# A change to a kernel

A Trainium2 kernel in raw Bass. Each change is traced through the code before it is run; then its result is given, and at the end why.

## The inputs

From the reference program:

~~~python
kernel_name = 'mk_conv_attn_hybrid_d2_conv_nchw128_r4_6133c3'
~~~

The reference program's inputs, by name, type and shape:

~~~text
x: float32 [16, 32, 56, 56]
L0_conv_w2: float32 [32, 32, 1, 3]
L0_conv_p6w: float32 [1, 32, 7, 1]
L0_conv_w7: float32 [32, 1, 1, 5]
L0_conv_w8: float32 [32, 1, 5, 5]
L0_conv_p9w: float32 [1, 1, 7, 32]
L1_attn_Wq: float32 [32, 32]
L1_attn_bq: float32 [32]
L1_attn_Wk: float32 [32, 32]
L1_attn_bk: float32 [32]
L1_attn_Wv: float32 [32, 32]
L1_attn_bv: float32 [32]
L1_ffn_router_w: float32 [32, 8]
L1_ffn_router_b: float32 [8]
L1_ffn_expert_w: float32 [8, 32, 32]
L1_ffn_expert_b: float32 [8, 32]
~~~

## The kernel

This version passes the check below. Parts that the changes do not touch are left out, as marked.

~~~python
import math
from contextlib import ExitStack
from typing import NamedTuple
import numpy as np
import concourse.bass as bass
from concourse import mybir
F32 = mybir.dt.float32
F16 = mybir.dt.float16
ALU = mybir.AluOpType
ACT = mybir.ActivationFunctionType
AX = mybir.AxisListType
N, C, H, W = 16, 32, 56, 56
P = 128
G = P // C
NG = N // G
T = H * W
TILE = 448
NT = T // TILE
# ... lines 19 to 24 left out
XW, XTOP, XLEFT = W + 6, 4, 6
XLEN = (H + 2 * XTOP) * XW + 12
XS_LEN = XLEN - 2 * (G - 1)
YW, YTOP, YLEFT = W + 4, 3, 2
YLEN = (H + 2 * YTOP) * YW + 8
YS_LEN = (H + YTOP) * YW + 4
GR = 2 * XW
ORDER_0, ORDER = 15, 55
ORDER_F = 29
class Ahead(NamedTuple):
# ... lines 35 to 44 left out
    w_in: object
    w_zero: object
# ... lines 47 to 57 left out
def newton_rsqrt(link, eng, r, v, t):
    link(eng.tensor_tensor(t, r, r, ALU.mult))
    link(eng.tensor_tensor(t, t, v, ALU.mult))
    link(eng.tensor_scalar(t, t, -0.5, 1.5, ALU.mult, ALU.add))
    return link(eng.tensor_tensor(r, r, t, ALU.mult))
# ... lines 63 to 81 left out
def finish_tensors(nc, ctx):
    def sb(name, shape, dt=F32):
        return ctx.enter_context(nc.sbuf_tensor("fi_" + name, shape, dt))
    def sem(name):
        return ctx.enter_context(nc.semaphore("fi_" + name))
    return Ahead(sb("ident", [P, P]), sb("ident16", [P, P], F16), sb("rev", [P, E]), sb("wv", [P, C + 1]),
                 sb("wv0", [P, C + 1]), sb("wz", [P, WZ]), sb("wz0", [P, WZ]), sb("wz16", [P, WZ], F16),
                 sb("SUMS", [P, 2, NC * P]), sb("RES", [P, 2, NC, C]), sem("w_in"), sem("w_zero"), sem("w_step"),
                 sem("w_ready"), [sem(f"sums_in{b}") for b in range(2)], [sem(f"res_in{b}") for b in range(2)])
def prepare(nc, x, wts, scr):
    with ExitStack() as ctx:
# ... lines 93 to 96 left out
        def sem(name):
            return ctx.enter_context(nc.semaphore(name))
# ... lines 99 to 116 left out
        Xp = sb("Xp", [P, XLEN])
        T2 = sb("T2", [P, YLEN])
        TT = sb("TT", [P, 2, 4 * G, P])
        stacks = sb("stacks", [P, G * XS_LEN])
        XS = stacks[:].rearrange("p (n l) -> p n l", n=G)
        stacks2 = sb("stacks2", [P, G * YS_LEN])
        T2S = stacks2[:].rearrange("p (n l) -> p n l", n=G)
        XI = T2[:, 0:T]
# ... lines 125 to 128 left out
        TK, XH = sb("TK", [P, NC, C]), sb("XH", [P, NC, C])
        YU, KS = sb("YU", [P, NC * P], F16), sb("KS", [P, T], F16)
        first = token_places(TK[:], XH[:], YU[:], KS[:])
        own = [first]
# ... lines 133 to 137 left out
                                    v[:, NC * C:NC * C + NC * P // 2].bitcast(F16),
                                    v[:, NC * C + NC * P // 2:size].bitcast(F16)))
        stats = sb("stats", [P, NT, 6])
        mv = sb("mv", [P, 2])
        var, rs, tmp1 = sb("var", [P, 1]), sb("rs", [P, 1]), sb("tmp1", [P, 1])
        gsb, gT = sb("gsb", [P, G * P]), sb("gT", [P, G * P])
        adder = sb("adder", [P, P])
        lhs10 = sb("lhs10", [P, 2, G, C])
        lsum, lvar, lrs, ltmp = (sb(n, [P, NC]) for n in ("lsum", "lvar", "lrs", "ltmp"))
        psA = ps("psA", [P, 2, 512])
        psT = ps("psT", [P, 2, 512])
        psG = ps("psG", [P, 512])
        psQ = ps("psQ", [P, 3, 512])
        names = ("w_in w_zero w_dve w_pe x_in xi_used t2_zero xp_ready xs_in stat_var stat_std conv3_full conv5_full "
                 "q_full t2_ready t2s_in t_full t_free gram_done lhs10_ready x1_ready tok_out tk_in tm_cen tm_sq tm_var "
                 "tm_std taps_done gram_out gram_sum xh_ready y_high res_ready res_out val_ready val_out y16_ready k_full ks_ready ks_out u_hi "
                 "u_ready us_out order")
        (w_in, w_zero, w_dve, w_pe, x_in, xi_used, t2_zero, xp_ready, xs_in, stat_var, stat_std, conv3_full, conv5_full,
         q_full, t2_ready, t2s_in, t_full, t_free, gram_done, lhs10_ready, x1_ready, tok_out, tk_in, tm_cen, tm_sq,
         tm_var, tm_std, taps_done, gram_out, gram_sum, xh_ready, y_high, res_ready, res_out, val_ready, val_out, y16_ready, k_full, ks_ready, ks_out,
         u_hi, u_ready, us_out, order) = map(sem, names.split())
        block = ctx.enter_context(nc.Block())
        x_g = x.rearrange("(g n) c h w -> g (n c) (h w)", n=G)
        tok_g = scr["tokens"].rearrange("(g n) p f -> g p n f", n=G)
        def image(name, r):
            return scr[name][bass.ds(r, 1)].rearrange("a p f -> (a p) f")
# ... lines 164 to 176 stand in the diff
        def yrows(ap, row, col, rows=TR):
            a = row * YW + col
            return ap[..., a:a + rows * YW].rearrange("p (r w) -> p r w", w=YW)[:, :, 0:W]
        @block.sync
        def _(sp):
            def load(g):
                sp.dma_start(XI, x_g[bass.ds(g, 1)].rearrange("a p t -> (a p) t")).then_inc(x_in, 16)
            load(0)
            for dst, name in ((ident, "ident"), (ident16, "ident16"), (eye4, "eye4"), (w8s, "w8s"), (w8e, "w8e"),
                              (w7e, "w7e")):
                sp.dma_start(dst[:], wts[name]).then_inc(w_in, 16)
            sp.dma_start(p6[:], wts["p6"]).then_inc(w_in, 16)
            sp.dma_start(p9[:].rearrange("p a c -> p (a c)"), wts["p9"]).then_inc(w_in, 16)
            sp.wait_ge(w_zero, 1)
            sp.dma_start(lhs2[0:C, 0, :], wts["w2t"][0]).then_inc(w_in, 16)
            sp.dma_start(lhs2[C:2 * C, 0, :], wts["w2t"][2]).then_inc(w_in, 16)
            sp.dma_start(lhs2[0:C, 1, :], wts["w2t"][1]).then_inc(w_in, 16)
            sp.dma_start(wqk[1:C, :, :], wts["wqk"][1:C, :].rearrange("p (a c) -> p a c", a=2)).then_inc(w_in, 16)
            sp.dma_start(wqk[0:1, :, :], wts["bqk"].rearrange("p (a c) -> p a c", a=2)).then_inc(w_in, 16)
            sp.dma_start(wqk0[1:C, :, :], wts["wqk"][0:1, :].broadcast_to([C - 1, 2 * C]).rearrange(
# ... lines 197 to 203 stand in the diff
                sp.wait_ge(val_ready, r + 1)
                sp.dma_start(image("val", r), z.XH.rearrange("p k c -> p (k c)")).then_inc(val_out, 16)
                if n + 1 < G and not alone:
                    if n == 0:
# ... lines 208 to 256 stand in the diff
                    for n in range(G):
                        last = nc.tensor.matmul(psA[C * n:C * n + C, i % 2, 0:TILE], lhs2[:, j, :],
                                                xrows(XS[:, n], XTOP + TR * i, XLEFT - 1 + j),
                                                start=(j == 0), stop=(j == 1))
# ... lines 261 to 289 stand in the diff
                            w, v = lhs8[:, j, :], xrows(XS[:, n], TR * i + 2 * j, 2)
                        else:
                            w, v = lhs10[:, j - 5, n, :], yrows(T2S[:, n], TR * i + YTOP * (6 - j), YLEFT)
                        last = nc.tensor.matmul(o, w, v, start=(j == 0), stop=(j == 6))
                    if j == 6:
                        last.then_inc(conv5_full, 1)
                    if j < len(beside):
                        part, *args = beside[j]
                        part(*args)
            def turn_output(g):
                pe.wait_ge(x1_ready, g * NT + NT)
                for k in range(NT):
                    u = G * NT + k
                    pe.wait_ge(t_free, g * TSETS + u - 1)
                    for q in range(min(G, NC - G * k)):
                        a = (G * k + q) * P
                        last = nc.tensor.transpose(psT[:, u % 2, q * P:(q + 1) * P], X1[:, a:a + P], ident[:])
                    last.then_inc(t_full, 1)
            def turn_keys(m, n, s, z=first):
                if s == 0:
                    pe.wait_ge(y16_ready, m * G + n + 1)
                if s == 0 and z is not first:
# ... lines 312 to 319 left out
            def queries(m, n, i, z=first):
# ... lines 321 to 324 left out
                nc.tensor.matmul(psQ[:, (KSETS + i) % 3, 0:TILE], mstack[:], z.KS[:, i * TILE:(i + 1) * TILE],
                                 start=True, stop=True).then_inc(q_full, 1)
            def step(g, new, old, more):
                m = g - 1
                def keys_of(n):
                    return [(turn_keys, m, n, s) for s in range(KSETS)] if old else []
                def queries_of(n):
                    return [(queries, m, n, i) for i in range(NT)] if old else []
                def run(parts):
                    for part, *args in parts:
                        part(*args)
                if not new:
                    for n in range(G):
                        for s in range(KSETS):
                            turn_keys(m, n, s, own[n])
# ... lines 340 to 368 stand in the diff
                    turn_output(g)
# ... lines 370 to 376 stand in the diff
                act.wait_ge(conv3_full, g * NT + i + 1)
                nc.scalar.activation(yrows(T2[:], YTOP + TR * i, YLEFT),
# ... lines 379 to 397 stand in the diff
                if n >= 1 and z is first:
                    act.wait_ge(us_out, m * G * 16 + n * 16)
                act.wait_ge(xh_ready, m * G + n + 1)
                for s in (0, 2):
                    nc.scalar.activation(z.Y16[:, :, s, :], z.XH, ACT.Copy).then_inc(y_high, 1)
            def keys(m, n, z=first):
                for s in range(KSETS):
                    a = 8 * s * P
                    w = min(8 * P, T - a)
                    act.wait_ge(k_full, (m * G + n) * KSETS + s + 1)
                    nc.scalar.activation(z.KS[:, a:a + w], psQ[:, s % 3].bitcast(F16)[:, 0:w], ACT.Copy).then_inc(ks_ready, 1)
            def query_high(m, n, tiles=range(NT), z=first):
                for i in tiles:
                    act.wait_ge(q_full, (m * G + n) * NT + i + 1)
                    nc.scalar.activation(z.US[:, i * TILE:(i + 1) * TILE], psQ[:, (KSETS + i) % 3, 0:TILE],
                                         ACT.Copy).then_inc(u_hi, 1)
            def step(g, new, old, more):
                m = g - 1
                if old and not new:
# ... lines 417 to 422 stand in the diff
                            high_parts(m, n, own[n])
                        if n >= 1:
                            query_high(m, n - 1, z=own[n - 1])
                    return
                if old:
# ... lines 428 to 477 stand in the diff
                if new:
                    act.wait_ge(conv5_full, g * NT + NT)
                    tm4 = TM.rearrange("p (n k c) -> p n k c", n=G, k=NC)
                    for k in range(NT):
                        u = G * NT + k
                        q = min(G, NC - G * k)
                        act.wait_ge(t_full, g * TSETS + u + 1)
                        v = psT[:, u % 2, 0:q * P].rearrange("p (q n c) -> p n q c", n=G, c=C)
                        nc.scalar.activation(TK[:, G * k:G * k + q, :], v[:, 0], ACT.Copy)
                        nc.scalar.activation(tm4[:, 1:G, G * k:G * k + q, :], v[:, 1:G], ACT.Copy).then_inc(t_free, 1)
                if old:
                    act.wait_ge(ks_out, m * G * 16 + G * 16)
# ... lines 490 to 496 stand in the diff
                if old:
                    for n in range(G):
# ... lines 499 to 505 stand in the diff
            base = [0]
            def mark(ins):
                done[0] += 1
                return ins.then_inc(order, 1)
            def settled():
                dve.wait_ge(order, base[0] + done[0])
            def link(ins):
                mark(ins)
                settled()
            nc.vector.memset(lhs2[:], 0.0)
            nc.vector.memset(wqk[:], 0.0)
            nc.vector.memset(wqk0[:], 0.0).then_inc(w_zero, 1)
            nc.vector.memset(Xp[:], 0.0)
            nc.vector.memset(X1[:, T:NC * P], 0.0)
            nc.vector.memset(lhs10[:], 0.0).then_inc(w_zero, 1)
            dve.wait_ge(w_zero, 2)
            dve.wait_ge(w_in, 16 * NW)
# ... lines 523 to 535 left out
            last.then_inc(w_dve, 1)
            dve.wait_ge(w_pe, 1)
            link(nc.vector.tensor_scalar(mfull[:], psG[:, 0:P], 1.0 / math.sqrt(C), None, ALU.mult))
# ... lines 539 to 543 left out
            nc.vector.memset(tmp1[:], 0.0).then_inc(w_dve, 1)
            x3 = X1[:, 0:T].rearrange("p (r w) -> p r w", w=W)
            xi3 = XI.rearrange("p (r w) -> p r w", w=W)
            def statistics(g):
                dve.wait_ge(x_in, g * 16 + 16)
# ... lines 549 to 553 left out
                nc.vector.tensor_scalar(var[:], mv[:, 1:2], GN_EPS, None, ALU.add).then_inc(stat_var, 1)
            def normalise(g):
                dve.wait_ge(stat_std, g + 1)
                link(nc.vector.reciprocal(rs[:], rs[:]))
                newton_rsqrt(link, nc.vector, rs[:], var[:], tmp1[:])
                nc.vector.tensor_scalar(xrows(Xp[:], XTOP, XLEFT, H), xi3, mv[:, 0:1], rs[:],
                                        ALU.subtract, ALU.mult).then_inc(xp_ready, 1)
            def taps5(rows):
                for i in rows:
                    link(nc.vector.scalar_tensor_tensor(out=x3, in0=xrows(Xp[:], 2 * i, 10, H), scalar=w8e[:, i:i + 1],
                                                        in1=x3, op0=ALU.mult, op1=ALU.add))
            def per_token(a):
                return a[:].unsqueeze(2).broadcast_to([P, NC, C])
            def token_norm(m, n, fill, z=first):
                r = m * G + n
                if n == 0 or z is not first:
                    dve.wait_ge(t_free, m * TSETS + TSETS)
                else:
                    dve.wait_ge(tk_in, m * (G - 1) * 16 + n * 16)
                link(nc.vector.tensor_reduce(lsum[:], z.TK, AX.X, ALU.add))
                link(nc.vector.tensor_scalar(lsum[:], lsum[:], 1.0 / C, None, ALU.mult))
                if n >= 1 and z is first:
                    dve.wait_ge(val_out, m * G * 16 + n * 16)
                nc.vector.tensor_tensor(z.XH, z.TK, per_token(lsum), ALU.subtract).then_inc(tm_cen, 1)
                if fill:
                    taps5(fill)
                dve.wait_ge(tm_sq, r + 1)
                link(nc.vector.tensor_reduce(lvar[:], z.SQ, AX.X, ALU.add))
                nc.vector.tensor_scalar(lvar[:], lvar[:], 1.0 / C, LN_EPS, ALU.mult, ALU.add).then_inc(tm_var, 1)
                dve.wait_ge(tm_std, r + 1)
                link(nc.vector.reciprocal(lrs[:], lrs[:]))
                newton_rsqrt(link, nc.vector, lrs[:], lvar[:], ltmp[:])
                nc.vector.tensor_tensor(z.XH, z.XH, per_token(lrs), ALU.mult).then_inc(xh_ready, 1)
                dve.wait_ge(xh_ready, r + 1)
                dve.wait_ge(y_high, r * 2 + 1)
                link(nc.vector.tensor_tensor(z.Y16[:, :, 1, :], z.XH, z.Y16[:, :, 0, :], ALU.subtract))
                link(nc.vector.tensor_copy(z.Y16[:, :, 3, :], z.Y16[:, :, 1, :]))
                dve.wait_ge(y_high, r * 2 + 2)
                nc.vector.memset(z.Y16[:, :, :, 0:1], 1.0).then_inc(y16_ready, 1)
                dve.wait_ge(res_ready, r + 1)
                nc.vector.memset(z.XH[:, :, 0:1], 1.0).then_inc(val_ready, 1)
            def query_low(m, n, z=first):
# ... lines 596 to 599 left out
            def taps_row(rows):
                for i in rows:
                    last = nc.vector.scalar_tensor_tensor(out=x3, in0=yrows(T2[:], YTOP, i, H), scalar=w7e[:, i:i + 1],
# ... lines 603 to 607 left out
            def mixing(g):
                dve.wait_ge(gram_done, g * 2 * G + 2 * G)
                nc.vector.tensor_copy(gsb[:], psG[:]).then_inc(gram_out, 1)
# ... lines 611 to 613 left out
                for s in range(G):
                    for i, t in ((0, s), (1, G - 1 - s)):
                        if i == 0 or s < G - 1:
                            v = psT[C * s:C * s + C, 1 - i].rearrange("p (n s c) -> p s n c", n=G, s=G)[:, t]
                            last = nc.vector.tensor_tensor(lhs10[C * s:C * s + C, i], v, p69[C * s:C * s + C, i].unsqueeze(
                                1).broadcast_to([C, G, C]), ALU.mult)
                last.then_inc(lhs10_ready, 1)
            def step(g, new, old, more):
                m = g - 1
                if old:
                    base[0] = FIRST + (g - 1) * ORDER if new else base[0] + done[0]
                done[0] = 0
                def add(tiles):
                    for i in tiles:
                        dve.wait_ge(conv5_full, g * NT + i + 1)
                        v = X1[:, i * TILE:(i + 1) * TILE]
                        nc.vector.tensor_tensor(v, psA[:, (NT + i) % 2, 0:TILE], v, ALU.add).then_inc(x1_ready, 1)
                if old and not new:
                    for n in range(G + 1):
                        if n < G:
                            token_norm(m, n, (), own[n])
# ... lines 635 to 642 stand in the diff
                        dve.wait_ge(t_full, g * TSETS)
                    nc.vector.scalar_tensor_tensor(out=x3, in0=xrows(Xp[:], 0, 10, H), scalar=w8e[:, 0:1], in1=xi3,
                                                   op0=ALU.mult, op1=ALU.add).then_inc(xi_used, 1)
                    dve.wait_ge(xi_used, g + 1)
                    inside, end = YTOP * YW + YLEFT, (YTOP + H - 1) * YW + YLEFT + W
                    nc.vector.memset(T2[:, 0:inside], 0.0)
                    nc.vector.memset(T2[:, inside + W:inside + W + (H - 1) * YW].rearrange(
# ... lines 650 to 658 stand in the diff
                    dve.wait_ge(t2_ready, g * NT + NT)
                    taps_row((0, 1))
                if old:
                    query_low(m, 1)
                    token_norm(m, 2, ())
                if new:
                    mixing(g)
                    taps_row((2, 3, 4))
                    dve.wait_ge(taps_done, g + 1)
# ... lines 668 to 670 left out
                if new:
                    add((1,))
                if old:
                    token_norm(m, 3, ())
                if new:
                    add((2,))
                    if more:
                        statistics(g + 1)
                    add((3,))
                    if more:
                        normalise(g + 1)
                    add((4,))
                if old:
                    query_low(m, 3)
                if new:
                    add((5, 6))
                if old:
                    dve.wait_ge(val_out, m * G * 16 + G * 16)
                if more:
                    assert done[0] == (ORDER if old else ORDER_0), done[0]
            statistics(0)
# ... lines 692 to 698 stand in the diff
            return ctx.enter_context(nc.sbuf_tensor("at_" + name, shape, dt))
        def ps(name, shape, dt=F32):
            return ctx.enter_context(nc.psum_tensor("at_" + name, shape, dt))
        def sem(name):
            return ctx.enter_context(nc.semaphore("at_" + name))
        B = 3
        HALF = P // 2
        NF = NC - 1
        TF = NF * P
        QUADS = NF // G
        STEPS = NT * QUADS + 1
        SU = 2 * STEPS
        XPAIRS = 2 * STEPS
        AHEAD = 6
        PRS = 6
        LOADS = 6
        KS, US, UH = sb("KS", [P, B, T], F16), sb("US", [P, B, T], F16), sb("UH", [P, B, T], F16)
# ... lines 716 to 728 left out
        k_in = [sem(f"k_in{b}") for b in range(B)]
        names = "c_in s_full p_ready p_used v_full x_full x_done negm_ready mrow_ready m_in o_ready order"
        (c_in, s_full, p_ready, p_used, v_full, x_full, x_done, negm_ready, mrow_ready, m_in, o_ready,
         order) = map(sem, names.split())
        o_out = [sem(f"o_out{b}") for b in range(B)]
# ... lines 734 to 736 left out
        def place(m, pair):
# ... lines 738 to 742 left out
        def pairs_of(n, s):
            m, first = (n + 1, 2 * (s + AHEAD)) if s + AHEAD < STEPS else (n + 2, 2 * (s + AHEAD - STEPS))
            return [(m, first), (m, first + 1)] if m < N else []
# ... lines 746 to 748 left out
        def _(sp):
# ... lines 750 to 764 left out
            def store(n):
                sp.wait_ge(o_ready, n * NT + NT)
                sp.dma_start(scr["sums"][n], O[:, n % B]).then_inc(o_out[n % B], 16)
            def finish_weights():
                sp.wait_ge(fin.w_zero, 1)
                sp.dma_start(fin.ident[:], wts["ident"]).then_inc(fin.w_in, 16)
                sp.dma_start(fin.ident16[:], wts["ident16"]).then_inc(fin.w_in, 16)
                sp.dma_start(fin.rev[:], wts["rev"]).then_inc(fin.w_in, 16)
                for dst, dst0, w, b, n in ((fin.wv, fin.wv0, "Wv", "bv", C), (fin.wz, fin.wz0, "wz", "bz", WZ)):
                    for s in range(G):
                        sp.dma_start(dst[C * s + 1:C * s + C, 0:n], wts[w][1:C, :]).then_inc(fin.w_in, 16)
                        sp.dma_start(dst[C * s:C * s + 1, 0:n], wts[b]).then_inc(fin.w_in, 16)
                        sp.dma_start(dst0[C * s + 1:C * s + C, 0:n], wts[w][0:1, :].broadcast_to([C - 1, n])).then_inc(
                            fin.w_in, 16)
# ... lines 779 to 787 left out
            for n in range(N):
# ... lines 789 to 793 left out
                store(n)
# ... lines 795 to 800 left out
        def _(pe):
# ... lines 802 to 818 left out
            def maxima(m, pair):
                b, at = m % B, place(m, pair)
# ... lines 821 to 918 left out
        def _(pool):
            for t in (fin.wv, fin.wv0, fin.wz, fin.wz0):
                nc.gpsimd.memset(t[:], 0.0)
            nc.gpsimd.memset(fin.SUMS[:, :, T:NC * P], 1.0).then_inc(fin.w_zero, 1)
            pool.wait_ge(fin.w_zero, 1)
            pool.wait_ge(fin.w_in, 16 * FI_LOADS)
# ... lines 925 to 935 left out
        def _(dve):
            def maxima(m, pair):
                at = place(m, pair)
# ... lines 939 to 946 left out
            def max_parts(m):
                dve.wait_ge(x_done, place(m, XPAIRS - 1) + 2)
# ... lines 949 to 963 left out
            def step(n, s):
                pairs = pairs_of(n, s)
                if turns(n, s):
                    max_parts(n + 1)
                    dve.wait_ge(negm_ready, 2 * n + 4)
                if pairs:
                    maxima(*pairs[0])
                if turns(n, s):
                    max_halves(n + 1)
                if pairs:
                    maxima(*pairs[1])
            for pair in range(XPAIRS):
                maxima(0, pair)
            for s in range(STEPS - AHEAD, STEPS):
                step(-1, s)
            for n in range(N):
                for s in range(STEPS):
                    step(n, s)
def finish(nc, scr, out, fin):
    with ExitStack() as ctx:
# ... lines 984 to 987 left out
        def sem(name):
            return ctx.enter_context(nc.semaphore("fi_" + name))
# ... lines 990 to 1001 left out
        XH, SQ = sb("XH", [P, NC, C]), sb("SQ", [P, NC, C])
# ... lines 1003 to 1014 left out
        (o_full, o_done, t1_ready, t1_cen, t1_sq, t1_var, t1_std, xh_ready, z_high, z16_ready, k_full, zs_ready,
         l_full, lg_ready, gap_ready, gap_exp, gates_ready, e_full, we_ready, half_folded, folded, set_done, out_ready,
         order) = map(sem, names.split())
        out_done = [sem(f"out_done{b}") for b in range(2)]
# ... lines 1019 to 1023 left out
        def steps(eng, step):
            for n in range(FIRST):
                step(n, n % TURN, n // 2)
            with eng.Fori(0, (N - TURN) // TURN) as i:
                for n in range(FIRST, FIRST + TURN):
                    step(i * TURN + n, n % TURN, i * 2 + n // 2)
            for n in range(N - 1, N + 1):
                step(n, n % TURN, n // 2)
# ... lines 1032 to 1034 left out
        def _(sp):
# ... lines 1036 to 1044 left out
            def store(n, b):
                o = out[bass.ds(n, 1)].rearrange("a c h w -> (a c) (h w)")
                full = QSETS - 1
                sp.wait_ge(out_ready, n + 1)
                for q in range(G):
                    sp.dma_start(o[:, 0:full * G * P].rearrange("c (k q p) -> c k q p", q=G, p=P)[:, :, q],
                                 OUT[C * q:C * q + C, b, 0:full * P].rearrange("c (k p) -> c k p", p=P)).then_inc(
                                     out_done[b], 16)
                sp.dma_start(o[:, full * G * P:T], OUT[0:C, b, full * P:full * P + LAST]).then_inc(out_done[b], 16)
            def step(n, c, r):
                b = c % 2
                if beyond(n, 0) and (not isinstance(n, int) or n + 1 < N):
                    load(n + 1, 1 - b)
                if beyond(n, 1):
                    store(n - 2, b)
            steps(sp, step)
            store(N - 1, 1)
# ... lines 1062 to 1064 left out
        def _(pe):
# ... lines 1066 to 1113 left out
            def step(n, c, r):
                b = c % 2
                m, mb, mc = n - 1, 1 - b, (c - 1) % TURN
                old = beyond(n, 0)
                new = not isinstance(n, int) or n < N
                more = not isinstance(n, int) or n + 1 < N
                if more:
                    project(n + 1, mb, r + b, (0,))
                if old:
                    experts(m, mb, (2, 3, 4))
                if more:
                    project(n + 1, mb, r + b, (1,))
                if old:
                    experts(m, mb, (5, 6))
                if new:
                    pe.wait_ge(z16_ready, n + 1)
                    pe.wait_ge(z_high, n * 2 + 2)
                for s in range(KSETS):
                    if new:
                        turn_tokens(n, s)
                    if old:
                        experts(m, mb, (s + 7,))
                if new:
                    router(n, b)
                if old:
                    experts(m, mb, (11, 12))
                if new:
                    experts(n, b, (0, 1))
                if old:
                    sums(m, mc)
            pe.wait_ge(fin.w_ready, 1)
            project(0, 0, 0, (0, 1))
            steps(pe, step)
        @block.scalar
        def _(act):
# ... lines 1149 to 1155 left out
            def step(n, c, r):
                b = c % 2
                if not isinstance(n, int) or n < N:
                    act.wait_ge(t1_cen, n + 1)
                    nc.scalar.activation(SQ[:], XH[:], ACT.Square).then_inc(t1_sq, 1)
                    act.wait_ge(t1_var, n + 1)
                    nc.scalar.activation(lrs[:], lvar[:], ACT.Sqrt).then_inc(t1_std, 1)
                if beyond(n, 1):
                    to_image(n - 2, b, r - 1)
                if not isinstance(n, int) or n < N:
                    act.wait_ge(xh_ready, n + 1)
                    if beyond(n, 0):
                        act.wait_ge(k_full, n * KSETS)
                    for s in (0, 2):
                        nc.scalar.activation(Z16[:, :, s, :], XH[:], ACT.Copy).then_inc(z_high, 1)
                    for s in range(KSETS):
                        a = 8 * s * P
                        w = min(8 * P, TP - a)
                        act.wait_ge(k_full, n * KSETS + s + 1)
                        if s == 0 and beyond(n, 1):
                            act.wait_ge(e_full, n * NU - NU)
                        nc.scalar.activation(ZS[:, b, a:a + w], psK[:, s % 2, 0:w], ACT.Copy).then_inc(zs_ready, 1)
                    act.wait_ge(l_full, n + 1)
                    nc.scalar.activation(LG[:].rearrange("p k e -> p (k e)"), psL, ACT.Copy).then_inc(lg_ready, 1)
                    act.wait_ge(gap_ready, n + 1)
                    nc.scalar.activation(g2[:], gap[:], ACT.Exp).then_inc(gap_exp, 1)
            steps(act, step)
            to_image(N - 1, 1, (N - 1) // 2)
        @block.gpsimd
        def _(pool):
# ... lines 1186 to 1193 left out
            def step(n, c, r):
                b = c % 2
                if beyond(n, 0):
                    for s in range(QSETS + 1):
                        if s < QSETS:
                            pool.wait_ge(we_ready, n * NU - NU + min(2 * s + 2, NU))
                            fold(s, E // 2).then_inc(half_folded, 1)
                        if s >= 1:
                            pool.wait_ge(half_folded, n * QSETS - QSETS + s)
                            fold(s - 1, E // 4).then_inc(folded, 1)
                if not isinstance(n, int) or n + 1 < N:
                    residual(n + 1, (c + 1) % TURN, r + b)
            residual(0, 0, 0)
            steps(pool, step)
        @block.vector
        def _(dve):
# ... lines 1210 to 1244 left out
            def step(n, c, r):
                b = c % 2
                new = not isinstance(n, int) or n < N
                m, mb = (n - 1, 1 - b) if beyond(n, 0) else (None, None)
                if not new:
# ... lines 1250 to 1319 left out
            steps(dve, step)
# ... lines 1321 to 1355 left out
~~~

## The check

Each version is built for the chip and then run in the instruction-level simulator with its race detector on. The run must end, and the outputs must be finite and agree with the reference within bounds. A version can fail by a data race, a semaphore race, a deadlock, NaN or inf, wrong values, a read of memory that it has not written, or a refusal by the build. The simulator fills memory that was never written with NaN and refuses most reads of bytes that still belong to an earlier tile.

## Change 1, to the kernel above

~~~diff
--- before.py
+++ after.py
@@ -164,13 +164,14 @@
         NW = 14
         KSETS = 4
         TSETS = G * NT + NT
-        HALVES = (range(0, 4), range(4, NT))
-        def steps(eng, step):
-            step(0, True, False, True)
-            with eng.Fori(0, NG - 2) as i:
-                step(i + 1, True, True, True)
-            step(NG - 1, True, True, False)
-            step(NG, False, True, False)
+        HALVES = (range(0, 3), range(3, NT))
+        XS_CUT, YS_CUT = 32 * XW, 23 * YW
+        STRIPS = 16 * G * G
+        def steps(step):
+            for g in range(NG + 1):
+                step(g, g < NG, g >= 1, g + 1 < NG)
+        def turned_set(n, h, k):
+            return G * len(HALVES[0]) * h + n * len(HALVES[h]) + k - HALVES[h][0]
         def xrows(ap, row, col, rows=TR):
             a = row * XW + col
             return ap[..., a:a + rows * XW].rearrange("p (r w) -> p r w", w=XW)[:, :, 0:W]
@@ -197,7 +198,23 @@
                 "p (a c) -> p a c", a=2)).then_inc(w_in, 16)
             def load_tokens(r):
                 sp.dma_start(TK[:].rearrange("p k c -> p (k c)"), image("tokens", r)).then_inc(tk_in, 16)
+            def fill_stacks(g, h):
+                a, z = (0, XS_CUT) if h == 0 else (XS_CUT, XS_LEN)
+                for n in range(G):
+                    for s in range(G):
+                        sp.dma_start(XS[C * s:C * s + C, n, a:z],
+                                     Xp[C * n:C * n + C, 2 * s + a:2 * s + z]).then_inc(xs_in, 16)
+            def fill_stacks2(g, h):
+                a, z = (0, YS_CUT) if h == 0 else (YS_CUT, YS_LEN)
+                sp.wait_ge(t2_ready, g * NT + (3 if h == 0 else NT))
+                for n in range(G):
+                    for s in range(G):
+                        sp.dma_start(T2S[C * s:C * s + C, n, a:z],
+                                     T2[C * n:C * n + C, YW * s + a:YW * s + z]).then_inc(t2s_in, 16)
             def store(m, n, z=first, alone=False):
+                store_tokens(m, n, z, alone)
+                store_stacks(m, n, z)
+            def store_tokens(m, n, z=first, alone=False):
                 r = m * G + n
                 sp.wait_ge(res_ready, r + 1)
                 sp.dma_start(image("res", r), z.TK.rearrange("p k c -> p (k c)")).then_inc(res_out, 16)
@@ -208,49 +225,54 @@
                         sp.wait_ge(tok_out, m * 16 + 16)
                     sp.wait_ge(res_out, m * G * 16 + (n + 1) * 16)
                     load_tokens(r + 1)
+            def store_stacks(m, n, z=first):
+                r = m * G + n
                 sp.wait_ge(ks_ready, m * G * KSETS + (n + 1) * KSETS)
                 sp.dma_start(image("ks", r), z.KS).then_inc(ks_out, 16)
                 sp.wait_ge(u_ready, m * G * NT + (n + 1) * NT)
                 sp.dma_start(image("us", r), z.US).then_inc(us_out, 16)
             def step(g, new, old, more):
                 m = g - 1
-                if new:
-                    sp.wait_ge(xp_ready, g + 1)
-                    if old:
-                        sp.wait_ge(conv5_full, g * NT)
-                    for n in range(G):
-                        for s in range(G):
-                            sp.dma_start(XS[C * s:C * s + C, n, :],
-                                         Xp[C * n:C * n + C, 2 * s:2 * s + XS_LEN]).then_inc(xs_in, 16)
                 if old and not new:
                     for n in range(G):
                         store(m, n, own[n], True)
                     return
                 if old:
+                    sp.wait_ge(conv5_full, g * NT)
+                    fill_stacks(g, 1)
+                    sp.wait_ge(tok_out, m * 16 + 16)
+                    fill_stacks2(g, 0)
                     store(m, 0)
-                if new:
-                    sp.wait_ge(t2_ready, g * NT + NT)
-                    if old:
-                        sp.wait_ge(tok_out, m * 16 + 16)
-                    for n in range(G):
-                        for s in range(G):
-                            sp.dma_start(T2S[C * s:C * s + C, n, :],
-                                         T2[C * n:C * n + C, YW * s:YW * s + YS_LEN]).then_inc(t2s_in, 16)
+                else:
+                    sp.wait_ge(xp_ready, 1)
+                    fill_stacks(0, 0)
+                    fill_stacks(0, 1)
+                    fill_stacks2(0, 0)
+                fill_stacks2(g, 1)
                 if old:
                     store(m, 1)
-                    store(m, 2)
+                    store_tokens(m, 2)
                 if more:
                     sp.wait_ge(taps_done, g + 1)
-                    sp.wait_ge(t2s_in, g * 16 * G * G + 16 * G * G)
+                    sp.wait_ge(t2s_in, (g + 1) * 2 * STRIPS)
                     load(g + 1)
                 if old:
-                    store(m, 3)
-            steps(sp, step)
+                    store_stacks(m, 2)
+                    store_tokens(m, 3)
+                if more:
+                    sp.wait_ge(xp_ready, g + 2)
+                    sp.wait_ge(conv5_full, g * NT + 4)
+                    fill_stacks(g + 1, 0)
+                if old:
+                    store_stacks(m, 3)
+            steps(step)
             for done in (res_out, val_out, ks_out, us_out):
                 sp.wait_ge(done, N * 16)
         @block.tensor
         def _(pe):
             def conv3(g, i):
+                if i in (0, 3):
+                    pe.wait_ge(xs_in, (2 * g + 1 + i // 3) * STRIPS)
                 if i >= 2:
                     pe.wait_ge(t2_ready, g * NT + i - 1)
                 for j in range(2):
@@ -261,29 +283,29 @@
                 last.then_inc(conv3_full, 1)
             def turn_stack(g, n, h):
                 for k in HALVES[h]:
-                    u = n * NT + k
+                    u = turned_set(n, h, k)
                     if u >= 2:
                         pe.wait_ge(t_free, g * TSETS + u - 1)
                     for q in range(G):
                         a = (XTOP + 2 * (G * k + q)) * XW
                         last = nc.tensor.transpose(psT[0:GR, u % 2, q * P:(q + 1) * P], XS[:, n, a:a + GR], ident[:])
                     last.then_inc(t_full, 1)
-            def correlate(g, n, h, beside=()):
-                pe.wait_ge(t_free, g * TSETS + n * NT + HALVES[h][-1] + 1)
+            def correlate(g, n, h):
+                place = (h * G + n) % 2
+                pe.wait_ge(t_free, g * TSETS + turned_set(n, h, HALVES[h][-1]) + 1)
                 for i in range(G * len(HALVES[h])):
                     q = i % G
-                    last = nc.tensor.matmul(psG[C * q:C * q + C, n * P:(n + 1) * P], TT[0:GR, h, i, 0:C],
-                                            TT[0:GR, h, i, :], start=(h == 0 and i < G),
+                    last = nc.tensor.matmul(psG[C * q:C * q + C, n * P:(n + 1) * P], TT[0:GR, place, i, 0:C],
+                                            TT[0:GR, place, i, :], start=(h == 0 and i < G),
                                             stop=(h == 1 and i >= G * (len(HALVES[h]) - 1)))
                     if i == G * len(HALVES[h]) - 1:
                         last.then_inc(gram_done, 1)
-                    if i % G == G - 1 and i // G < len(beside):
-                        part, *args = beside[i // G]
-                        part(*args)
             def conv5(g, i, beside=()):
                 if i >= 2:
                     pe.wait_ge(x1_ready, g * NT + i - 1)
                 for j in range(7):
+                    if j == 5 and i in (0, 2):
+                        pe.wait_ge(t2s_in, (2 * g + 1 + i // 2) * STRIPS)
                     for n in range(G):
                         o = psA[C * n:C * n + C, (NT + i) % 2, 0:TILE]
                         if j < 5:
@@ -340,29 +362,26 @@
                         for i in range(NT):
                             queries(m, n, i, own[n])
                     return
-                run(keys_of(0))
-                run(queries_of(0))
+                for h in range(2):
+                    keys, queries_in = keys_of(h), queries_of(h)
+                    for i in ((0, 1, 2), (3, 4, 5, 6))[h]:
+                        conv3(g, i)
+                    turn_stack(g, 0, h)
+                    turn_stack(g, 1, h)
+                    correlate(g, 0, h)
+                    turn_stack(g, 2, h)
+                    correlate(g, 1, h)
+                    run(keys)
+                    turn_stack(g, 3, h)
+                    correlate(g, 2, h)
+                    run(queries_in[0:4])
+                    correlate(g, 3, h)
+                    run(queries_in[4:7])
                 if new:
-                    pe.wait_ge(xs_in, g * 16 * G * G + 16 * G * G)
-                    for i in range(NT):
-                        conv3(g, i)
-                    between = {(0, 1): keys_of(1), (1, 0): queries_of(1)[0:4], (1, 1): queries_of(1)[4:7],
-                               }
-                    turn_stack(g, 0, 0)
-                    turn_stack(g, 0, 1)
-                    for n in range(G):
-                        for h in range(2):
-                            part = between.get((n, h), [])
-                            inside = len(HALVES[h])
-                            correlate(g, n, h, part[0:inside])
-                            run(part[inside:])
-                            if n + 1 < G:
-                                turn_stack(g, n + 1, h)
                     for i in range(2):
                         pe.wait_ge(gram_out, g * 2 + i + 1)
                         nc.tensor.matmul(psT[:, i], adder[:], (gsb, gT)[i][:], start=True, stop=True).then_inc(gram_sum, 1)
                     pe.wait_ge(lhs10_ready, g + 1)
-                    pe.wait_ge(t2s_in, g * 16 * G * G + 16 * G * G)
                     between = {0: keys_of(2), 1: queries_of(2), 4: keys_of(3), 5: queries_of(3)}
                     for i in range(NT):
                         conv5(g, i, between.get(i, ()))
@@ -370,7 +389,7 @@
             pe.wait_ge(w_dve, 1)
             nc.tensor.matmul(psG[:, 0:P], wqkT4[:, 0], wqkT4[:, 1], start=True, stop=True).then_inc(w_pe, 1)
             pe.wait_ge(w_dve, 2)
-            steps(pe, step)
+            steps(step)
         @block.scalar
         def _(act):
             def to_t2(g, i):
@@ -379,19 +398,21 @@
                                      psA[:, i % 2, 0:TILE].rearrange("p (r w) -> p r w", w=W),
                                      ACT.Copy).then_inc(t2_ready, 1)
             def turned(g, n, h):
-                if n >= 1:
-                    act.wait_ge(gram_done, g * 2 * G + 2 * n + h - 1)
+                place = (h * G + n) % 2
+                if h * G + n >= 2:
+                    act.wait_ge(gram_done, g * 2 * G + h * G + n - 1)
                 for k in HALVES[h]:
-                    u = n * NT + k
+                    u = turned_set(n, h, k)
                     a = G * (k - HALVES[h][0])
                     act.wait_ge(t_full, g * TSETS + u + 1)
-                    nc.scalar.activation(TT[0:GR, h, a:a + G, :], psT[0:GR, u % 2].rearrange("p (q s) -> p q s", q=G),
+                    nc.scalar.activation(TT[0:GR, place, a:a + G, :], psT[0:GR, u % 2].rearrange("p (q s) -> p q s", q=G),
                                          ACT.Copy).then_inc(t_free, 1)
             def squares(m, n, z=first):
                 if n >= 1 and z is first:
                     act.wait_ge(ks_out, m * G * 16 + n * 16)
                 act.wait_ge(tm_cen, m * G + n + 1)
                 nc.scalar.activation(z.SQ, z.XH, ACT.Square).then_inc(tm_sq, 1)
+            def deviations(m, n):
                 act.wait_ge(tm_var, m * G + n + 1)
                 nc.scalar.activation(lrs[:], lvar[:], ACT.Sqrt).then_inc(tm_std, 1)
             def high_parts(m, n, z=first):
@@ -417,6 +438,7 @@
                     for n in range(G + 1):
                         if n < G:
                             squares(m, n, own[n])
+                            deviations(m, n)
                         if n >= 1:
                             keys(m, n - 1, own[n - 1])
                         if n < G:
@@ -428,50 +450,37 @@
                     act.wait_ge(t_free, g * TSETS)
                     act.dma_start(tok_g[bass.ds(m, 1), :, 1:G].rearrange("a p n f -> (a p) n f"),
                                   TM.rearrange("p (n f) -> p n f", n=G)[:, 1:G]).then_inc(tok_out, 16)
-                    squares(m, 0)
-                    high_parts(m, 0)
-                    keys(m, 0)
-                    query_high(m, 0)
-                if new:
-                    act.wait_ge(t2_zero, g + 1)
-                    for i in range(NT):
+                act.wait_ge(t2_zero, g + 1)
+                for h in range(2):
+                    for i in ((0, 1, 2), (3, 4, 5, 6))[h]:
                         to_t2(g, i)
-                if new:
-                    turned(g, 0, 0)
-                    turned(g, 0, 1)
-                if old:
-                    squares(m, 1)
-                if new:
-                    turned(g, 1, 0)
-                if old:
-                    high_parts(m, 1)
-                if old:
-                    keys(m, 1)
-                if new:
-                    turned(g, 1, 1)
-                if old:
-                    query_high(m, 1, range(0, 4))
-                if new:
-                    turned(g, 2, 0)
-                if old:
-                    query_high(m, 1, range(4, NT))
-                if new:
-                    turned(g, 2, 1)
+                    if old:
+                        squares(m, h)
+                    turned(g, 0, h)
+                    if old:
+                        deviations(m, h)
+                    turned(g, 1, h)
+                    turned(g, 2, h)
+                    if old:
+                        high_parts(m, h)
+                        keys(m, h)
+                    turned(g, 3, h)
+                    if old:
+                        query_high(m, h)
                 if old:
                     squares(m, 2)
-                if new:
-                    turned(g, 3, 0)
-                    turned(g, 3, 1)
-                if old:
+                    deviations(m, 2)
                     high_parts(m, 2)
                     keys(m, 2)
                     query_high(m, 2)
                     squares(m, 3)
+                    deviations(m, 3)
                     high_parts(m, 3)
-                    keys(m, 3)
                 if more:
                     act.wait_ge(stat_var, g + 2)
                     nc.scalar.activation(rs[:], var[:], ACT.Sqrt).then_inc(stat_std, 1)
+                if old:
+                    keys(m, 3)
                 if old:
                     query_high(m, 3)
                     act.wait_ge(res_out, m * G * 16 + G * 16)
@@ -490,7 +499,7 @@
                     act.wait_ge(us_out, m * G * 16 + G * 16)
             act.wait_ge(stat_var, 1)
             nc.scalar.activation(rs[:], var[:], ACT.Sqrt).then_inc(stat_std, 1)
-            steps(act, step)
+            steps(step)
         @block.gpsimd
         def _(pool):
             def step(g, new, old, more):
@@ -499,7 +508,7 @@
                         pool.wait_ge(xh_ready, (g - 1) * G + n + 1)
                         z = first if new else own[n]
                         nc.gpsimd.tensor_tensor(z.TK, z.TK, z.XH, ALU.add).then_inc(res_ready, 1)
-            steps(pool, step)
+            steps(step)
         @block.vector
         def _(dve):
             done = [0]
@@ -635,8 +644,6 @@
                         if n >= 1:
                             query_low(m, n - 1, own[n - 1])
                     return
-                if old:
-                    token_norm(m, 0, ())
                 if new:
                     dve.wait_ge(xp_ready, g + 1)
                     if old:
@@ -650,9 +657,12 @@
                         "p (r w) -> p r w", w=YW)[:, :, 0:YW - W], 0.0)
                     nc.vector.memset(T2[:, end:YLEN], 0.0).then_inc(t2_zero, 1)
                 if old:
+                    token_norm(m, 0, ())
+                if new:
+                    taps5((1, 2) if old else (1, 2, 3, 4))
+                if old:
                     query_low(m, 0)
-                if new:
-                    taps5((1, 2, 3) if old else (1, 2, 3, 4))
+                    taps5((3,))
                 if old:
                     token_norm(m, 1, (4,) if new else ())
                 if new:
@@ -692,7 +702,7 @@
             normalise(0)
             base[0] = done[0]
             FIRST = done[0] + ORDER_0
-            steps(dve, step)
+            steps(step)
 def attend(nc, wts, scr, fin):
     with ExitStack() as ctx:
         def sb(name, shape, dt=F32):
~~~

### Trace

1. Hunks in order.
- Constants: `HALVES` becomes (0..2),(3..6); `XS_CUT`, `YS_CUT` and `STRIPS` are added; `steps` is unrolled; `turned_set` renumbers the transposed sets.
- SP: `fill_stacks`/`fill_stacks2` split each stack fill into two column halves, on `xs_in` and `t2s_in`. `store` is split in two and the step order changes.
- PE: `conv3` waits on `xs_in` at i=0 and i=3. `turn_stack` uses new set numbers. `correlate` uses `place` in `TT`. `conv5` waits on `t2s_in` at j=5 for i=0 and i=2. The step loop becomes halves outside, images inside, which touches bank `psG`.
- ACT: `turned` places, a split `deviations`, a new order.
- Pool: only the `steps` call changes.
- DVE: `token_norm(m, 0)` moves after the T2 clear, and `taps5` rows are regrouped.

2. Shapes. XLEN = 64*62+12 = 3980, XS_LEN = 3974, XS_CUT = 1984, STRIPS = 16*4*4 = 256. One `fill_stacks` call issues 16 DMAs of 16 each, so 256. Half 0 fills columns 0..1983. `conv3` at i=2 reads last at row 27, column 27*62+6+55 = 1735. `turn_stack` at k=2, q=3 ends at 26*62+124 = 1736. Both lie inside half 0, so the cut itself is adequate.

3. Does the T2 cut hold? YS_CUT = 1380. The source for s=3 ends at 180+1380 = 1560, the end of row 25. Three `t2_ready` increments cover rows 3..26. `conv5` at i=1, j=5 reads rows 11..18 of T2S, below row 23. From i=2 the second half is awaited. The geometry fits.

4. Set numbers. `turned_set` gives n*3+k = 0..11 for h=0 and 12+4n+(k-3) = 12..27 for h=1. PE and ACT walk them in the same ascending order, then `turn_output` takes 28..34, and TSETS = 35. `place` is n%2. For n=2, h=0, `turned` waits for `gram_done` 8g+1, which is `correlate` of n=0. For n=0, h=1 it waits for 8g+3, which is `correlate` of n=2, the last user of place 0. `TT` has 16 entries and the longer half needs 16. Sound.

5. Does early refilling of XS overwrite live data? `fill_stacks(g + 1, 0)` follows `conv5_full >= g*NT + 4`, so i = 0..3 are finished. At i=4, `conv5` reads XS from row 32, column 1986 upward, clear of 0..1983. Half 1 waits for all seven: `sp.wait_ge(conv5_full, g * NT)` in the next step. T2S half 0 comes after that same wait. These overwrites are ordered.

6. What does the `xs_in` wait prove? For g=0, SP runs:
`sp.wait_ge(xp_ready, 1)`
`fill_stacks(0, 0)`
`fill_stacks(0, 1)`
That is 32 DMAs on one semaphore, total 512, with nothing waiting between the two calls. PE runs `pe.wait_ge(xs_in, (2 * g + 1 + i // 3) * STRIPS)`, i.e. 256 at i=0. Could some of that 256 come from half 1? Each DMA posts its count engine by engine, and the page "DMA: Bandwidth & Descriptors" of the Trainium skill says completion is not FIFO per issuing engine. It also says two DMAs in flight that share a semaphore can fill the count for each other. Increments of half 1 can therefore satisfy the wait while part of half 0 is outstanding. The operands are C=32 partitions, and on HWDGE any engines not used are credited at once, so the mixture is real.

7. Is there another line that closes it? Nothing else tells PE that half 0 has landed before `conv3(0, 0)`: its `t2_ready` wait begins only at i=2 and comes from ACT. The previous code had one fill per group and waited for its whole total, which is unambiguous; that property is gone. The middle trip g=1 has the same form: half 0 raises 512 to 768, SP waits only on `conv5_full` 7, then issues half 1 (to 1024), while PE waits for 768. `conv5_full` 7 says nothing about `xs_in` 768.

8. `t2s_in` repeats the pattern. `fill_stacks2(0, 0)` and `fill_stacks2(0, 1)` are separated by `t2_ready` 3 against 7, with no wait on `t2s_in`. PE at `conv5` i=0 waits for 256 while up to 512 may be in flight. The wait in front of `load(g + 1)` takes the full 2*STRIPS per group and is sound.

9. The PSUM group. `start=(h == 0 and i < G)` is unchanged, but the nesting was n outside and h inside; now all n run h=0 before any h=1. `correlate(0, 0)` writes `psG` columns 0..127 on the four quadrants. `correlate(1, 0)` then issues `start` on columns 128..255 of the same bank and quadrants. The page "PSUM — Partial Sum Buffer" states that such a matmul clears the written bits of the entire 2 KiB bank on those quadrants. For n=0, h=1 begins with `start=False` on clear bits: it overwrites, and the h=0 sum is lost.

10. Extent: after n=3 starts, the bits for n=0,1,2 are clear, so three of four images keep only sets k=3..6 and only n=3 keeps both halves. `mixing` copies `psG` into `gsb` and from there `lhs10` is derived, so three sevenths of those Gram terms vanish for n=0..2. The values would be finite and wrong on every schedule, but a comparison of outputs comes only at the end of the run.

11. Deadlock? For old groups, PE's `keys_of(0)` needs `y16_ready`, which DVE gives inside `token_norm(m, 0)` after the T2 clear. That normalisation needs `tm_sq` (`squares` after three `to_t2`), `tm_std` (`deviations` after `turned(g, 0, 0)`) and `y_high` (`high_parts` after `turned(g, 2, 0)`, which needs `correlate(g, 0, 0)`). PE issues all of those before the keys. `turned(g, 3, 0)` needs `correlate(g, 1, 0)`, also before the keys. SP's `store(m, 0)` waits for `u_ready`, reached through `query_high(m, 0)`, which follows `turned(g, 3, 0)`. No cycle appears in the printed lines.

12. The DVE order count: row 3 moves into the `if old` branch, rows 1..4 still run once each for old groups, so ORDER is unchanged at 55.

13. Weighing. Two faults stand. The `psG` loss is certain in the numbers but visible only at the final comparison. The shared `xs_in` count is met at the first `conv3` of group 0, where the wait for 256 can be met by different sets of increments, and a race detector reports it during the run. The forecast is a semaphore race first, with wrong values the alternative should the detector take DMAs of one queue as ordered.

Verdict before the run: it fails with a semaphore race (chance of passing: 4 in 100).

### Result

The version failed with a semaphore race.

~~~text
SemaphoreRace: PE (I-513) waits for semaphore $108 xs_in >= 256, which can be met by SP (I-69) (incremented it to 16), SP (I-70) (incremented it to 32), SP (I-71) (incremented it to 48), SP (I-72) (incremented it to 64), SP (I-73) (incremented it to 80), SP (I-74) (incremented it to 96), SP (I-75) (incremented it to 112), SP (I-76) (incremented it to 128), SP (I-77) (incremented it to 144), SP (I-78) (incremented it to 160), SP (I-79) (incremented it to 176), SP (I-80) (incremented it to 192), SP (I-81) (incremented it to 208), SP (I-82) (incremented it to 224), SP (I-83) (incremented it to 240), SP (I-84) (incremented it to 256) and also by SP (I-78) (incremented it to 160), SP (I-79) (incremented it to 176), SP (I-80) (incremented it to 192), SP (I-81) (incremented it to 208), SP (I-82) (incremented it to 224), SP (I-83) (incremented it to 240), SP (I-84) (incremented it to 256), SP (I
~~~

## Trying a fix

Step 6 found it: PE (I-513) waits for xs_in >= 256 at conv3(0, 0), and SP (I-69) to (I-84) are half 0, yet other increments fit; the message is cut. Each half needs its own count, as does t2s_in (step 8). Step 9's repeated psG start is mended too.

~~~diff
--- before.py
+++ after.py
@@ -152,9 +152,9 @@
                  "q_full t2_ready t2s_in t_full t_free gram_done lhs10_ready x1_ready tok_out tk_in tm_cen tm_sq tm_var "
                  "tm_std taps_done gram_out gram_sum xh_ready y_high res_ready res_out val_ready val_out y16_ready k_full ks_ready ks_out u_hi "
-                 "u_ready us_out order")
+                 "u_ready us_out order xs_late t2s_late")
         (w_in, w_zero, w_dve, w_pe, x_in, xi_used, t2_zero, xp_ready, xs_in, stat_var, stat_std, conv3_full, conv5_full,
          q_full, t2_ready, t2s_in, t_full, t_free, gram_done, lhs10_ready, x1_ready, tok_out, tk_in, tm_cen, tm_sq,
          tm_var, tm_std, taps_done, gram_out, gram_sum, xh_ready, y_high, res_ready, res_out, val_ready, val_out, y16_ready, k_full, ks_ready, ks_out,
-         u_hi, u_ready, us_out, order) = map(sem, names.split())
+         u_hi, u_ready, us_out, order, xs_late, t2s_late) = map(sem, names.split())
         block = ctx.enter_context(nc.Block())
         x_g = x.rearrange("(g n) c h w -> g (n c) (h w)", n=G)
@@ -168,4 +168,5 @@
         XS_CUT, YS_CUT = 32 * XW, 23 * YW
         STRIPS = 16 * G * G
+        xs_half, t2s_half = (xs_in, xs_late), (t2s_in, t2s_late)
         def steps(step):
             for g in range(NG + 1):
@@ -204,5 +205,5 @@
                     for s in range(G):
                         sp.dma_start(XS[C * s:C * s + C, n, a:z],
-                                     Xp[C * n:C * n + C, 2 * s + a:2 * s + z]).then_inc(xs_in, 16)
+                                     Xp[C * n:C * n + C, 2 * s + a:2 * s + z]).then_inc(xs_half[h], 16)
             def fill_stacks2(g, h):
                 a, z = (0, YS_CUT) if h == 0 else (YS_CUT, YS_LEN)
@@ -211,5 +212,5 @@
                     for s in range(G):
                         sp.dma_start(T2S[C * s:C * s + C, n, a:z],
-                                     T2[C * n:C * n + C, YW * s + a:YW * s + z]).then_inc(t2s_in, 16)
+                                     T2[C * n:C * n + C, YW * s + a:YW * s + z]).then_inc(t2s_half[h], 16)
             def store(m, n, z=first, alone=False):
                 store_tokens(m, n, z, alone)
@@ -255,5 +256,6 @@
                 if more:
                     sp.wait_ge(taps_done, g + 1)
-                    sp.wait_ge(t2s_in, (g + 1) * 2 * STRIPS)
+                    for landed in t2s_half:
+                        sp.wait_ge(landed, (g + 1) * STRIPS)
                     load(g + 1)
                 if old:
@@ -273,5 +275,5 @@
             def conv3(g, i):
                 if i in (0, 3):
-                    pe.wait_ge(xs_in, (2 * g + 1 + i // 3) * STRIPS)
+                    pe.wait_ge(xs_half[i // 3], (g + 1) * STRIPS)
                 if i >= 2:
                     pe.wait_ge(t2_ready, g * NT + i - 1)
@@ -297,5 +299,5 @@
                     q = i % G
                     last = nc.tensor.matmul(psG[C * q:C * q + C, n * P:(n + 1) * P], TT[0:GR, place, i, 0:C],
-                                            TT[0:GR, place, i, :], start=(h == 0 and i < G),
+                                            TT[0:GR, place, i, :], start=(h == 0 and n == 0 and i < G),
                                             stop=(h == 1 and i >= G * (len(HALVES[h]) - 1)))
                     if i == G * len(HALVES[h]) - 1:
@@ -306,5 +308,5 @@
                 for j in range(7):
                     if j == 5 and i in (0, 2):
-                        pe.wait_ge(t2s_in, (2 * g + 1 + i // 2) * STRIPS)
+                        pe.wait_ge(t2s_half[i // 2], (g + 1) * STRIPS)
                     for n in range(G):
                         o = psA[C * n:C * n + C, (NT + i) % 2, 0:TILE]
~~~

Each wait now takes the whole total that its own half has reached, and the next group's fill of that half is issued only after conv5_full, so no foreign increment fits. In psG only image 0 starts each quadrant; the other images overwrite on clear bits and both halves add. Risks are two more semaphores, the interleaved sums in the simulator, and a reordered wait that rests on left-out lines. The printed order shows no cycle, so passing is more likely than not. Chance of passing: 72 in 100.

The patched version stopped with an error in the simulator.

~~~text
RuntimeError: I-766: start=False matmul into psG outside an open accumulation group in that PSUM bank (none started, already stopped, or the data belongs to another group): missing start=True?
~~~

### A second try, on top of the first

The first try held as far as this run went: no race on xs_in is reported, and a fault in its psG line shows. I-766 is a start=False matmul into psG with no group open. In each quadrant correlate(0, 0) starts the one group, and the three other images join it. The line `stop=(h == 1 and i >= G * (len(HALVES[h]) - 1)))` still stops per image, so correlate(0, 1) ends the group in all four quadrants, and correlate(1, 1) follows with start=False. Counting PE's printed instructions from conv3(0, 0) lands within one of that matmul, so this is the likely place, far past correlate(1, 0). A repair is to stop the shared group only in the last image, n == G - 1; restoring the starts would lose the half 0 sums again.

~~~diff
--- before.py
+++ after.py
@@ -300,5 +300,5 @@
                     last = nc.tensor.matmul(psG[C * q:C * q + C, n * P:(n + 1) * P], TT[0:GR, place, i, 0:C],
                                             TT[0:GR, place, i, :], start=(h == 0 and n == 0 and i < G),
-                                            stop=(h == 1 and i >= G * (len(HALVES[h]) - 1)))
+                                            stop=(h == 1 and n == G - 1 and i >= G * (len(HALVES[h]) - 1)))
                     if i == G * len(HALVES[h]) - 1:
                         last.then_inc(gram_done, 1)
~~~

Each quadrant of psG now has one start in correlate(0, 0) and one stop at the end of correlate(3, 1), so every start=False matmul between them meets an open group. `mixing` reads psG only after all eight gram_done counts, hence after the stop. The sums are unchanged by the flag. What remains is that the run has not yet reached the later groups, where the new order of stores and waits could still show a race. Chance of passing: 80 in 100.

The patched version passed the check.

The patched version passed: the simulator accepts one start and one stop per `psG` quadrant, and no later race showed. It was not run on a chip. The patch cures the fault and keeps every half fill and early refill, at the price of two more semaphores. The `t2s_in` split was never tested alone. Try 2's place for the refused matmul comes from a count of printed lines, not from the message.

## Why change 1 failed

The deciding rule is in the Trainium skill's DMA page: DMAs in flight that share a semaphore can fill the count for each other, and completion is not FIFO per issuing engine. Before the change each group had one fill per stack, and PE waited for its whole total. On a chip `conv3` could read XS columns that had not landed (not run).

The second fault follows from the skill's PSUM page. A matmul with `start` clears the written bits of the whole 2 KiB bank on its quadrants, so a later `start=False` matmul of another open group there overwrites its partial sum. Before the change each image ran both halves before the next image's `start`. Images that share one `start`, in matmuls without `skip_group_check`, also need one last `stop` in the simulator, which refuses such a `start=False` matmul after it. On a chip, by the same page, that flag has no observable effect, so the early `stop` was a fault for the check alone.

The trace in hindsight. Step 6 decided it, and step 7 found nothing that closes it.

One inference in step 6 is false: "The operands are C=32 partitions, and on HWDGE any engines not used are credited at once, so the mixture is real." For 32 partitions on both sides, k is 16, the largest divisor up to 16, so 16 − 16 = 0 is credited at once. The mixture comes from 16 engines finishing independently.

The result settles step 13's doubt whether DMAs of one queue count as ordered: their completion increments do not.

Steps 9 and 10 name a second fault, `start` per image in `psG`. By the PSUM page it is real; the first run stopped before reaching it, and no run tested it alone. The message after try 1 shows that the simulator also follows open groups, so step 13's "visible only at the final comparison" leaves out that the run may be refused earlier. The trace did not consider `stop`, which had to move to the last image. In the patched version `start` comes once per quadrant and group of images, and step 8's `t2s_in` fault is gone too.

To carry over. When one DMA fill is split into parts that are awaited separately, check that every later part on the same semaphore is ordered after the wait for the earlier part, or after the earlier part has landed in full. When the loops over accumulation groups in one PSUM bank are interchanged, check which `start` clears the bits of groups still open, and, once the groups are joined under one `start`, that the `stop` comes only with the last of them, as the simulator demands of matmuls without `skip_group_check`.
